# A change to a kernel

A Trainium2 kernel in Tile for eight cores. Each change is traced through the code before it is run; then its result is given, and at the end why.

## The inputs

From the reference program:

~~~python
kernel_name = 'mk_flamingo_gated_d2_seqx_r4_94df68'
~~~

The reference program's inputs, by name, type and shape, before any split over the cores:

~~~text
x: bfloat16 [8, 512, 256]
ctx_1024: bfloat16 [8, 512, 256]
g_xattn: bfloat16 [2]
g_ffn: bfloat16 [2]
L0_xattn_Wq: bfloat16 [256, 256]
L0_xattn_Wk: bfloat16 [256, 256]
L0_xattn_Wv: bfloat16 [256, 256]
L0_ffn_router_weight: bfloat16 [64, 256]
L0_ffn_expert_bias: bfloat16 [64]
L0_ffn_w1: bfloat16 [64, 256, 128]
L0_ffn_w2: bfloat16 [64, 128, 256]
L0_ffn_sw1: bfloat16 [512, 256]
L0_ffn_sw2: bfloat16 [256, 512]
L1_xattn_Wq: bfloat16 [256, 256]
L1_xattn_bq: bfloat16 [256]
L1_xattn_Wk: bfloat16 [256, 256]
L1_xattn_bk: bfloat16 [256]
L1_xattn_Wv: bfloat16 [256, 256]
L1_xattn_bv: bfloat16 [256]
L1_xattn_Wo: bfloat16 [256, 256]
L1_ffn_Wg: bfloat16 [8, 256]
L1_ffn_W1: bfloat16 [8, 704, 256]
L1_ffn_W2: bfloat16 [8, 256, 704]
L1_ffn_W3: bfloat16 [8, 704, 256]
~~~

## The kernel

This version passes the check below.

~~~python
from contextlib import ExitStack
import concourse.bass as bass
from concourse import mybir
F32 = mybir.dt.float32
BF = mybir.dt.bfloat16
HF = mybir.dt.float16
ALU = mybir.AluOpType
ACT = mybir.ActivationFunctionType
AX = mybir.AxisListType
GROUPS = [list(range(8))]
NT = 4
CAP = 96
def input_shard_spec():
    c8 = ("core_a", "core_b", "hbm")
    return {
        "x": (c8, None, None),
        "ctx_1024": (c8, None, None),
        "L1_ffn_W1": (c8, None, None),
        "L1_ffn_W2": (c8, None, None),
        "L1_ffn_W3": (c8, None, None),
    }
def kernel(tc, ins, outs):
    nc = tc.nc
    out = outs[0]
    ins = {k: v[:] for k, v in ins.items()}
    V, S, G, PE = nc.vector, nc.scalar, nc.gpsimd, nc.tensor
    pid = nc.vector.partition_id()
    with (
        tc.sbuf_pool(name="const", bufs=1) as cp,
        tc.sbuf_pool(name="work", bufs=2) as wp,
        tc.psum_pool(name="ps", bufs=2) as pp,
        tc.psum_pool(name="acc", bufs=4) as ap_,
        ExitStack() as late,
    ):
        def ps(shape=None, dt=F32):
            t = pp.tile([128, 2, 512], F32, name="ps", tag="ps")
            return t
        def acc():
            return ap_.tile([128, 512], F32, name="acc", tag="acc")
        def acc1():
            return ap_.tile([128, 1, 512], F32, name="acc", tag="acc")
        moe0 = ExitStack()
        mp = moe0.enter_context(tc.sbuf_pool(name="moe0", bufs=1, side="right"))
        pre = ExitStack()
        rp = pre.enter_context(tc.sbuf_pool(name="pre", bufs=1, side="right"))
        xb = cp.tile([128, NT, 256], BF, name="xb")
        nc.sync.dma_start(out=xb[:], in_=ins["x"][0].rearrange("(i p) d -> p i d", p=128))
        cb = cp.tile([128, NT, 256], BF, name="cb")
        nc.scalar.dma_start(out=cb[:], in_=ins["ctx_1024"][0].rearrange("(i p) d -> p i d", p=128))
        def load_k(name):
            t = cp.tile([128, 2, 256], BF, name=name)
            nc.sync.dma_start(out=t[:], in_=ins[name].rearrange("(p k) e -> p k e", k=2))
            return t
        def load_n(name, eng):
            t = cp.tile([128, 2, 256], BF, name=name)
            eng.dma_start(out=t[:], in_=ins[name].rearrange("(t p) e -> p t e", p=128))
            return t
        wk0 = load_k("L0_xattn_Wk")
        wq0 = load_k("L0_xattn_Wq")
        wv0 = load_k("L0_xattn_Wv")
        gx = cp.tile([128, 4], F32, name="gx")
        gb = cp.tile([128, 4], BF, name="gb")
        nc.scalar.dma_start(out=gb[:, 0:2], in_=ins["g_xattn"].unsqueeze(0).to_broadcast([128, 2]))
        nc.scalar.dma_start(out=gb[:, 2:4], in_=ins["g_ffn"].unsqueeze(0).to_broadcast([128, 2]))
        w1e = rp.tile([128, 6, 256], BF, name="w1e")
        w3e = rp.tile([128, 6, 256], BF, name="w3e")
        for t, nm in ((w1e, "L1_ffn_W1"), (w3e, "L1_ffn_W3")):
            nc.scalar.dma_start(out=t[:, 0:5, :], in_=ins[nm][0, 0:640, :].rearrange("(t p) d -> p t d", p=128))
            nc.scalar.dma_start(out=t[0:64, 5, :], in_=ins[nm][0, 640:704, :])
        w2e = rp.tile([128, 2, 704], BF, name="w2e")
        nc.scalar.dma_start(out=w2e[:], in_=ins["L1_ffn_W2"][0].rearrange("(t p) h -> p t h", p=128))
        rw = cp.tile([64, 256], BF, name="rw")
        nc.sync.dma_start(out=rw[:], in_=ins["L0_ffn_router_weight"])
        ebias = cp.tile([128, 64], BF, name="ebias")
        nc.sync.dma_start(out=ebias[:], in_=ins["L0_ffn_expert_bias"].unsqueeze(0).to_broadcast([128, 64]))
        sw1 = mp.tile([128, 4, 256], BF, name="sw1")
        nc.sync.dma_start(out=sw1[:], in_=ins["L0_ffn_sw1"].rearrange("(t p) d -> p t d", p=128))
        sw2 = mp.tile([128, 2, 512], BF, name="sw2")
        nc.sync.dma_start(out=sw2[:], in_=ins["L0_ffn_sw2"].rearrange("(t p) f -> p t f", p=128))
        wq1 = load_n("L1_xattn_Wq", nc.scalar)
        wk1 = load_n("L1_xattn_Wk", nc.scalar)
        wv1 = load_n("L1_xattn_Wv", nc.scalar)
        wo1 = load_n("L1_xattn_Wo", nc.scalar)
        wg1 = cp.tile([8, 256], BF, name="wg1")
        nc.scalar.dma_start(out=wg1[:], in_=ins["L1_ffn_Wg"])
        bqp = cp.tile([128, 4], BF, name="bqp")
        bkp = cp.tile([128, 4], BF, name="bkp")
        G.memset(bqp[:], 0.0)
        G.memset(bkp[:], 0.0)
        for j in range(4):
            G.memset(bkp[32 * j:32 * j + 1, :], 1.0)
        with nc.allow_non_contiguous_dma("small bias"):
            for j in range(4):
                for t, nm in ((bqp, "L1_xattn_bq"), (bkp, "L1_xattn_bk")):
                    nc.sync.dma_start(
                        out=t[32 * j + 1:32 * j + 17, :],
                        in_=ins[nm].rearrange("(t j m) -> j m t", j=4, m=16)[j],
                    )
        bvb = cp.tile([128, 256], BF, name="bvb")
        nc.sync.dma_start(out=bvb[:], in_=ins["L1_xattn_bv"].unsqueeze(0).to_broadcast([128, 256]))
        def load_chunk(c):
            s = slice(8 * c, 8 * c + 8)
            w1c = mp.tile([128, 8, 2, 128], BF, name="w1c", tag="w1c", bufs=4)
            w2c = mp.tile([128, 8, 256], BF, name="w2c", tag="w2c", bufs=4)
            nc.sync.dma_start(out=w1c[:], in_=ins["L0_ffn_w1"][s].rearrange("e (p k) f -> p e k f", k=2))
            nc.sync.dma_start(out=w2c[:], in_=ins["L0_ffn_w2"][s].rearrange("e f h -> f e h"))
            return w1c, w2c
        identf = cp.tile([128, 128], F32, name="identf")
        G.memset(identf[:], 1.0)
        G.affine_select(identf[:], identf[:], pattern=[[-1, 128]], compare_op=ALU.is_equal, fill=0.0, base=0, channel_multiplier=1)
        ident = cp.tile([128, 128], BF, name="ident")
        V.tensor_copy(ident[:], identf[:])
        identh = cp.tile([128, 128], HF, name="identh")
        V.tensor_copy(identh[:], identf[:])
        cmask = cp.tile([128, 128], F32, name="cmask")
        G.memset(cmask[:], 0.0)
        G.affine_select(cmask[:], cmask[:], pattern=[[-1, 128]], compare_op=ALU.is_ge, fill=-1e30, base=0, channel_multiplier=1)
        upper = cp.tile([128, 128], BF, name="upper")
        G.memset(upper[:], 1.0)
        G.affine_select(upper[:], upper[:], pattern=[[1, 128]], compare_op=ALU.is_gt, fill=0.0, base=0, channel_multiplier=-1)
        onesb = cp.tile([128, 128], BF, name="onesb")
        G.memset(onesb[:], 1.0)
        before = cp.tile([128, 8, 8], F32, name="before")
        G.memset(before[:], 1.0)
        G.affine_select(before[:], before[:], pattern=[[1, 8], [-1, 8]], compare_op=ALU.is_gt, fill=0.0, base=0, channel_multiplier=0)
        mhalf = cp.tile([128, NT], F32, name="mhalf")
        G.memset(mhalf[:], -0.5)
        S.activation(gx[:], gb[:], ACT.Tanh)
        def transpose_to(dst, src, m, k=128, dt=BF, eng=None):
            p = ps()
            if dt == BF:
                pv = p[:].bitcast(BF) if hasattr(p[:], "bitcast") else p[:]
                pv = pv.rearrange("p a b -> p (a b)")[0:m, 0:k]
                PE.transpose(pv, src, ident[0:k, 0:k])
            else:
                pv = p[:].rearrange("p a b -> p (a b)")[0:m, 0:k]
                PE.transpose(pv, src, identf[0:k, 0:k])
            (eng or V).tensor_copy(dst, pv) if eng is not S else S.copy(dst, pv)
        def ps_bf(p):
            return p[:].rearrange("p a b -> p (a b)").bitcast(BF)
        ctxT = cp.tile([128, 2, 512], BF, name="ctxT")
        for k in range(2):
            p = acc1()
            pv = ps_bf(p)
            for i in range(NT):
                PE.transpose(pv[:, i * 128:(i + 1) * 128], cb[:, i, k::2], ident[:])
            V.tensor_copy(ctxT[:, k, :], pv[:, 0:512])
        wpk = rp.tile([128, 4352], BF, name="wpk")
        G.memset(wpk[:, 2816 + 5 * 256:], 0.0)
        wall = cp.tile([128, 8, 4352], BF, name="wall")
        for m, src in enumerate((w1e, w3e)):
            for k in range(2):
                p = acc1()
                pv = ps_bf(p)
                for t in range(6):
                    r = 128 if t < 5 else 64
                    PE.transpose(pv[:, t * 128:t * 128 + r], src[0:r, t, k::2], ident[0:r, 0:r])
                S.copy(wpk[:, m * 1408 + k * 704:m * 1408 + (k + 1) * 704], pv[:, 0:704])
        for t in range(6):
            r = 128 if t < 5 else 64
            p = acc1()
            pv = ps_bf(p)
            for dt_ in range(2):
                PE.transpose(pv[0:r, dt_ * 128:(dt_ + 1) * 128], w2e[:, dt_, t * 128:t * 128 + r], ident[:])
            S.copy(wpk[0:r, 2816 + t * 256:2816 + (t + 1) * 256], pv[0:r, 0:256])
        with tc.collective(replica_groups=GROUPS, shared_outs=[wall[:]], sems=1, stream="w") as cc:
            inc = cc.remote_dma_broadcast_einops(wall[:], wpk[:], remote_sem=cc.sems[0], repeat="R p f -> S p R f")
            cc.wait_inc(cc.sems[0], inc, acquire=[wall[:]])
        xr = cp.tile([128, NT, 256], F32, name="xr")
        V.tensor_copy(xr[:], xb[:])
        def layernorm():
            xn = wp.tile([128, NT, 256], F32, name="xn", tag="xn", bufs=1)
            mv = wp.tile([128, NT, 2], F32, name="mv", tag="mv")
            rs = wp.tile([128, NT], F32, name="rs", tag="rs")
            st = wp.tile([128, NT, 6], F32, name="st", tag="st")
            for i in range(NT):
                V.bn_stats(st[:, i, :], xr[:, i, :])
                V.bn_aggr(mv[:, i, :], st[:, i, :])
            V.tensor_scalar(rs[:], mv[:, :, 1], 1e-5, None, op0=ALU.add)
            G.tensor_tensor(rs[:], rs[:], mhalf[:], op=ALU.pow)
            for i in range(NT):
                V.tensor_scalar(xn[:, i, :], xr[:, i, :], mv[:, i, 0:1], rs[:, i:i + 1], op0=ALU.subtract, op1=ALU.mult)
            return xn
        def ln_transposed(name, lo=False, pool=cp):
            xn = layernorm()
            hi = pool.tile([128, 2, 512], HF, name=name)
            low = pool.tile([128, 2, 512], HF, name=name + "l") if lo else None
            for k in range(2):
                p = acc1()
                pf = p[:, 0, :]
                for i in range(NT):
                    PE.transpose(pf[:, i * 128:(i + 1) * 128], xn[:, i, k::2], identf[:])
                S.copy(hi[:, k, :], pf)
                if lo:
                    V.tensor_tensor(low[:, k, :], pf, hi[:, k, :], op=ALU.subtract)
            return hi, low
        kT = rp.tile([128, 2, 512], HF, name="kT0")
        for e in range(2):
            p = acc1()
            for k in range(2):
                PE.matmul(p[:, 0, :], wk0[:, k, e * 128:(e + 1) * 128], ctxT[:, k, :], start=k == 0, stop=k == 1)
            S.copy(kT[:, e, :], p[:, 0, :])
        v0 = rp.tile([128, NT, 256], HF, name="v0")
        for i in range(NT):
            p = acc1()
            for k in range(2):
                PE.matmul(p[:, 0, 0:256], ctxT[:, k, i * 128:(i + 1) * 128], wv0[:, k, :], start=k == 0, stop=k == 1)
            V.tensor_copy(v0[:, i, :], p[:, 0, 0:256])
        xT, _ = ln_transposed("xT0")
        qT = rp.tile([128, 2, 512], HF, name="qT0")
        for e in range(2):
            p = acc1()
            for k in range(2):
                PE.matmul(p[:, 0, :], wq0[:, k, e * 128:(e + 1) * 128], xT[:, k, :], start=k == 0, stop=k == 1)
            S.copy(qT[:, e, :], p[:, 0, :])
        for i in range(NT):
            n = (i + 1) * 128
            p = ps()
            sc = p[:, 0, 0:n]
            for e in range(2):
                PE.matmul(sc, qT[:, e, i * 128:n], kT[:, e, 0:n], start=e == 0, stop=e == 1)
            V.tensor_tensor(p[:, 0, n - 128:n], p[:, 0, n - 128:n], cmask[:], op=ALU.add)
            nm = wp.tile([128, 1], F32, name="nm", tag="nm")
            V.reduce_max(nm[:], sc, axis=AX.X)
            V.tensor_scalar(nm[:], nm[:], -0.0625, None, op0=ALU.mult)
            pr = wp.tile([128, 512], HF, name="pr", tag="pr")
            rsum = wp.tile([128, 1], F32, name="rsum", tag="rsum")
            S.activation(pr[:, 0:n], sc, ACT.Exp, bias=nm[:], scale=0.0625, accum_out=rsum[:])
            pt = acc1()
            ptv = ps_bf(pt).bitcast(HF)
            for j in range(i + 1):
                PE.transpose(ptv[:, j * 128:(j + 1) * 128], pr[:, j * 128:(j + 1) * 128], identh[:])
            pT = wp.tile([128, 512], HF, name="pT", tag="pT")
            V.tensor_copy(pT[:, 0:n], ptv[:, 0:n])
            o = acc()
            for j in range(i + 1):
                PE.matmul(o[:, 0:256], pT[:, j * 128:(j + 1) * 128], v0[:, j, :], start=j == 0, stop=j == i)
            rg = wp.tile([128, 1], F32, name="rg", tag="rg")
            V.reciprocal(rg[:], rsum[:])
            V.tensor_tensor(rg[:], rg[:], gx[:, 0:1], op=ALU.mult)
            V.scalar_tensor_tensor(xr[:, i, :], o[:, 0:256], rg[:], xr[:, i, :], op0=ALU.mult, op1=ALU.add)
        pre.close()
        gp = moe0.enter_context(tc.sbuf_pool(name="gate", bufs=1, side="right", reuse_waits="tile"))
        def transposed_weight(name, src, pad_cols):
            n = 512 if pad_cols else 256
            t = cp.tile([128, 2, n], BF, name=name)
            if pad_cols:
                G.memset(t[:], 0.0)
            for k in range(2):
                p = acc1()
                pv = ps_bf(p)
                for r in range(2):
                    PE.transpose(pv[:, r * 128:(r + 1) * 128], src[:, r, k::2], ident[:])
                if pad_cols:
                    dst = t[:, k, :].rearrange("p (h m) -> p h m", m=32)[:, :, 1:17]
                    V.tensor_copy(dst, pv[:, 0:256].rearrange("p (h m) -> p h m", m=16))
                else:
                    V.tensor_copy(t[:, k, :], pv[:, 0:256])
            return t
        def small_T(name, src, n):
            t = cp.tile([128, 2, n], BF, name=name)
            p = acc1()
            pv = ps_bf(p)
            for k in range(2):
                PE.transpose(pv[:, k * n:(k + 1) * n], src[:, k::2], ident[0:n, 0:n])
            V.tensor_copy(t[:], pv[:, 0:2 * n].rearrange("p (k n) -> p k n", k=2))
            return t
        rwT = small_T("rwT", rw, 64)
        wgT = small_T("wgT", wg1, 8)
        sw1T = cp.tile([128, 2, 512], BF, name="sw1T")
        for k in range(2):
            p = acc1()
            pv = ps_bf(p)
            for t in range(4):
                PE.transpose(pv[:, t * 128:(t + 1) * 128], sw1[:, t, k::2], ident[:])
            V.tensor_copy(sw1T[:, k, :], pv[:, 0:512])
        sw2T = cp.tile([128, 4, 256], BF, name="sw2T")
        for f in range(4):
            p = acc1()
            pv = ps_bf(p)
            for r in range(2):
                PE.transpose(pv[:, r * 128:(r + 1) * 128], sw2[:, r, f * 128:(f + 1) * 128], ident[:])
            V.tensor_copy(sw2T[:, f, :], pv[:, 0:256])
        hT, hTl = ln_transposed("xT1", lo=True)
        cw = cp.tile([128, NT, 64], F32, name="cw")
        sel = cp.tile([128, NT, 64], BF, name="sel")
        for i in range(NT):
            p = acc1()
            lg = p[:, 0, 0:64]
            q = 0
            for a in (hT, hTl):
                for k in range(2):
                    PE.matmul(lg, a[:, k, i * 128:(i + 1) * 128], rwT[:, k, :], start=q == 0, stop=q == 3)
                    q += 1
            sg = wp.tile([128, 64], F32, name="sg", tag="sg")
            S.activation(sg[:], lg, ACT.Sigmoid)
            sb = wp.tile([128, 64], F32, name="sb", tag="sb")
            V.tensor_tensor(sb[:], sg[:], ebias[:], op=ALU.add)
            m8 = wp.tile([128, 8], F32, name="m8", tag="m8")
            V.max(m8[:], sb[:])
            V.tensor_scalar(sel[:, i, :], sb[:], m8[:, 5:6], None, op0=ALU.is_ge)
            tot = wp.tile([128, 1], F32, name="tot", tag="tot")
            V.scalar_tensor_tensor(cw[:, i, :], sb[:], m8[:, 5:6], sg[:], op0=ALU.is_ge, op1=ALU.mult, accum_out=tot[:])
            V.tensor_scalar(tot[:], tot[:], 1e-20, None, op0=ALU.add)
            V.reciprocal(tot[:], tot[:])
            V.tensor_scalar(cw[:, i, :], cw[:, i, :], tot[:], None, op0=ALU.mult)
        cnt = cp.tile([128, 64], F32, name="cnt")
        p = acc1()
        for i in range(NT):
            PE.matmul(p[:, 0, 0:64], onesb[:], sel[:, i, :], start=i == 0, stop=i == NT - 1)
        V.tensor_copy(cnt[:], p[:, 0, 0:64])
        cnts = mp.tile([128, 8, 64], F32, name="cnts")
        with tc.collective(replica_groups=GROUPS, shared_outs=[cnts[:]], sems=1, stream="c") as cc:
            inc = cc.remote_dma_broadcast_einops(cnts[:], cnt[:], remote_sem=cc.sems[0], repeat="R p f -> S p R f")
            cc.wait_inc(cc.sems[0], inc, acquire=[cnts[:]])
        wqT = transposed_weight("wqT", wq1, True)
        wkT = transposed_weight("wkT", wk1, True)
        wvT = transposed_weight("wvT", wv1, False)
        wop = cp.tile([128, 2, 16, 32], BF, name="wop")
        G.memset(wop[:], 0.0)
        V.tensor_copy(wop[:, :, :, 0:16], wo1[:].rearrange("p t (h m) -> p t h m", m=16))
        woT = cp.tile([128, 4, 256], BF, name="woT")
        for t in range(4):
            p = acc1()
            pv = ps_bf(p)
            for r in range(2):
                PE.transpose(pv[:, r * 128:(r + 1) * 128], wop[:, r, 4 * t:4 * t + 4, :].rearrange("p h m -> p (h m)"), ident[:])
            V.tensor_copy(woT[:, t, :], pv[:, 0:256])
        k1T = cp.tile([128, 4, 512], HF, name="k1T")
        for t in range(4):
            p = acc1()
            for k in range(2):
                PE.matmul(p[:, 0, :], wkT[:, k, t * 128:(t + 1) * 128], ctxT[:, k, :], start=k == 0, stop=k == 1)
            V.tensor_scalar(k1T[:, t, :], p[:, 0, :], bkp[:, t:t + 1], None, op0=ALU.add)
        va = cp.tile([128, NT, 16, 32], HF, name="va")
        G.memset(va[:], 0.0)
        for i in range(NT):
            p = acc1()
            for k in range(2):
                PE.matmul(p[:, 0, 0:256], ctxT[:, k, i * 128:(i + 1) * 128], wvT[:, k, :], start=k == 0, stop=k == 1)
            V.tensor_tensor(va[:, i, :, 0:16], p[:, 0, 0:256].rearrange("p (h m) -> p h m", m=16), bvb[:].rearrange("p (h m) -> p h m", m=16), op=ALU.add)
        bef = cp.tile([128, 8, 1], F32, name="bef")
        V.tensor_copy(bef[:], before[:, bass.ds(pid, 1), :].rearrange("p a r -> p r a"))
        prod = mp.tile([128, 8, 64], F32, name="prod")
        V.tensor_tensor(prod[:], cnts[:], bef[:].to_broadcast([128, 8, 64]), op=ALU.mult)
        room = cp.tile([128, 64], F32, name="room")
        V.tensor_reduce(room[:], prod[:].rearrange("p r e -> p e r"), axis=AX.X, op=ALU.add)
        V.tensor_scalar(room[:], room[:], -1.0, float(CAP), op0=ALU.mult, op1=ALU.add)
        cwT = cp.tile([64, 512], HF, name="cwT")
        pT_ = ps()
        for i in range(NT):
            p = acc1()
            for j in range(i + 1):
                PE.matmul(p[:, 0, 0:64], upper[:] if j == i else onesb[:], sel[:, j, :], start=j == 0, stop=j == i)
            ok = wp.tile([128, 64], F32, name="ok", tag="ok")
            V.tensor_tensor(ok[:], p[:, 0, 0:64], room[:], op=ALU.is_lt)
            V.tensor_tensor(cw[:, i, :], cw[:, i, :], ok[:], op=ALU.mult)
            PE.transpose(pT_[0:64, 0, i * 128:(i + 1) * 128], cw[:, i, :], identf[:])
        V.tensor_copy(cwT[:], pT_[0:64, 0, :])
        cwd = nc.dram_tensor("cwd", [64, 512], HF, kind="Internal")[:]
        nc.sync.dma_start(out=cwd[:, :], in_=cwT[:])
        accs = [acc() for _ in range(NT)]
        hs = mp.tile([128, 4, 512], HF, name="hs")
        for f2 in range(2):
            p = ps()
            for a in range(2):
                f = 2 * f2 + a
                for k in range(2):
                    PE.matmul(p[:, a, :], sw1T[:, k, f * 128:(f + 1) * 128], hT[:, k, :], start=k == 0, stop=k == 1)
            S.activation(hs[:, 2 * f2:2 * f2 + 2, :], p[:], ACT.Gelu_apprx_tanh)
        for i in range(NT):
            for f in range(4):
                PE.matmul(accs[i][:, 0:256], hs[:, f, i * 128:(i + 1) * 128], sw2T[:, f, :], start=f == 0, stop=False)
        for e2 in range(32):
            if e2 % 4 == 0:
                w1c, w2c = load_chunk(e2 // 4)
                gt = gp.tile([128, 8, 512], HF, name="gt", tag="gt", bufs=2)
                nc.sync.dma_start(out=gt[:], in_=cwd[8 * (e2 // 4):8 * (e2 // 4) + 8, :].unsqueeze(0).to_broadcast([128, 8, 512]))
            p = ps()
            for a in range(2):
                for k in range(2):
                    PE.matmul(p[:, a, :], w1c[:, 2 * (e2 % 4) + a, k, :], hT[:, k, :], start=k == 0, stop=k == 1)
            hm = wp.tile([128, 2, 512], HF, name="hm", tag="hm")
            S.activation(hm[:], p[:], ACT.Gelu_apprx_tanh)
            hg = wp.tile([128, 2, 512], HF, name="hg", tag="hg")
            V.tensor_tensor(hg[:], hm[:], gt[:, 2 * (e2 % 4):2 * (e2 % 4) + 2, :], op=ALU.mult)
            for a in range(2):
                for i in range(NT):
                    PE.matmul(accs[i][:, 0:256], hg[:, a, i * 128:(i + 1) * 128], w2c[:, 2 * (e2 % 4) + a, :], start=False, stop=e2 == 31 and a == 1)
        for i in range(NT):
            V.scalar_tensor_tensor(xr[:, i, :], accs[i][:, 0:256], gx[:, 2:3], xr[:, i, :], op0=ALU.mult, op1=ALU.add)
        moe0.close()
        lp = late.enter_context(tc.sbuf_pool(name="late", bufs=1, side="right", reuse_waits="tile"))
        aT, _ = ln_transposed("xT2", pool=lp)
        q1T = lp.tile([128, 4, 512], HF, name="q1T")
        for t in range(4):
            p = ps()
            for k in range(2):
                PE.matmul(p[:, 0, :], wqT[:, k, t * 128:(t + 1) * 128], aT[:, k, :], start=k == 0, stop=k == 1)
            V.tensor_scalar(q1T[:, t, :], p[:, 0, :], bqp[:, t:t + 1], 0.25, op0=ALU.add, op1=ALU.mult)
        oT = lp.tile([128, 4, 512], HF, name="oT")
        lim = lp.tile([128, 4, 2], F32, name="lim")
        def attention():
            def scores(t, kt, a):
                p = ps()
                for b in range(2):
                    j = 2 * a + b
                    PE.matmul(p[:, b, :], k1T[32 * j:32 * j + 32, t, kt * 128:(kt + 1) * 128], q1T[32 * j:32 * j + 32, t, :], start=True, stop=True, tile_position=(32 * j, 0))
                return p
            def weigh(O, L, t, kt, e):
                for j in range(4):
                    PE.matmul(O[32 * j:32 * j + 32, :], va[:, kt, 4 * t + j, :], e[:, j, :], start=kt == 0, stop=kt == NT - 1, tile_position=(0, 32 * j))
                for j in range(4):
                    PE.matmul(L[32 * j:32 * j + 32, :], onesb[:, 0:32], e[:, j, :], start=kt == 0, stop=kt == NT - 1, tile_position=(0, 32 * j))
                if kt == NT - 1:
                    V.tensor_reduce(lim[:, t, 0:1], L[:], axis=AX.X, op=ALU.min)
                    V.tensor_reduce(lim[:, t, 1:2], L[:], axis=AX.X, op=ALU.max)
                    rl = lp.tile([128, 512], F32, name="rl", tag="rl", bufs=2)
                    for hf in range(2):
                        cs = slice(256 * hf, 256 * hf + 256)
                        V.reciprocal(rl[:, cs], L[:, cs])
                        V.tensor_tensor(oT[:, t, cs], O[:, cs], rl[:, cs], op=ALU.mult)
            todo = []
            for t in range(4):
                O = acc()
                L = acc()
                for kt in range(NT):
                    e = lp.tile([128, 4, 512], BF, name="pe", tag="pe", bufs=3)
                    for a in range(2):
                        p = scores(t, kt, a)
                        S.activation(e[:, 2 * a:2 * a + 2, :], p[:], ACT.Exp)
                    todo.append((O, L, t, kt, e))
                    if len(todo) > 1:
                        weigh(*todo.pop(0))
            weigh(*todo.pop(0))
        attention()
        okv = lp.tile([128, 4, 2], F32, name="okv")
        V.tensor_scalar(okv[:, :, 0], lim[:, :, 0], 1e-25, None, op0=ALU.is_ge)
        V.tensor_scalar(okv[:, :, 1], lim[:, :, 1], 1e30, None, op0=ALU.is_le)
        oks = lp.tile([128, 1], F32, name="oks")
        V.tensor_reduce(oks[:], okv[:].rearrange("p a b -> p (a b)"), axis=AX.X, op=ALU.add)
        okb = lp.tile([128, 1], BF, name="okb")
        V.tensor_copy(okb[:], oks[:])
        p = acc1()
        PE.matmul(p[0:1, 0, 0:1], okb[:], onesb[:, 0:1], start=True, stop=True)
        oki = lp.tile([1, 1], mybir.dt.int32, name="oki")
        V.tensor_copy(oki[:], p[0:1, 0, 0:1])
        okr = nc.values_load(oki[0:1, 0:1], min_val=0, max_val=1024)
        with tc.If(okr < 1024):
            for t in range(4):
                for i in range(NT):
                    nmx = lp.tile([128, 4, 32], F32, name="nmx", tag="nmx", bufs=2)
                    V.memset(nmx[:], 0.0)
                    for a in range(2):
                        p = ps()
                        for b in range(2):
                            j = 2 * a + b
                            PE.matmul(p[:, b, :], q1T[32 * j:32 * j + 32, t, i * 128:(i + 1) * 128], k1T[32 * j:32 * j + 32, t, :], start=True, stop=True, tile_position=(32 * j, 0))
                        V.tensor_reduce(nmx[:, 2 * a:2 * a + 2, 0], p[:], axis=AX.X, op=ALU.max)
                    V.tensor_scalar(nmx[:, :, 0], nmx[:, :, 0], -1.0, None, op0=ALU.mult)
                    p = acc1()
                    PE.transpose(p[:, 0, 0:128], nmx[:].rearrange("p a b -> p (a b)"), identf[:])
                    V.tensor_tensor(q1T[:, t, i * 128:(i + 1) * 128], q1T[:, t, i * 128:(i + 1) * 128], p[:, 0, 0:128], op=ALU.add)
            attention()
        for i in range(NT):
            o = acc()
            for t in range(4):
                PE.matmul(o[:, 0:256], oT[:, t, i * 128:(i + 1) * 128], woT[:, t, :], start=t == 0, stop=t == 3)
            V.scalar_tensor_tensor(xr[:, i, :], o[:, 0:256], gx[:, 1:2], xr[:, i, :], op0=ALU.mult, op1=ALU.add)
        fT, fTl = ln_transposed("xT3", lo=True, pool=lp)
        cg = lp.tile([128, NT, 8], F32, name="cg")
        for i in range(NT):
            p = ps()
            lg = p[:, 0, 0:8]
            q = 0
            for a in (fT, fTl):
                for k in range(2):
                    PE.matmul(lg, a[:, k, i * 128:(i + 1) * 128], wgT[:, k, :], start=q == 0, stop=q == 3)
                    q += 1
            m8 = wp.tile([128, 8], F32, name="m8b", tag="m8")
            lgs = wp.tile([128, 8], F32, name="lgs", tag="lgs")
            V.tensor_copy(lgs[:], lg)
            V.max(m8[:], lgs[:])
            nm = wp.tile([128, 1], F32, name="nm1", tag="nm")
            V.tensor_scalar(nm[:], m8[:, 0:1], -1.0, None, op0=ALU.mult)
            sm = wp.tile([128, 1], F32, name="sm", tag="rsum")
            ex = wp.tile([128, 8], F32, name="ex", tag="ex")
            S.activation(ex[:], lgs[:], ACT.Exp, bias=nm[:], accum_out=sm[:])
            V.reciprocal(sm[:], sm[:])
            V.tensor_scalar(ex[:], ex[:], sm[:], None, op0=ALU.mult)
            tot = wp.tile([128, 1], F32, name="tot1", tag="tot")
            V.scalar_tensor_tensor(cg[:, i, :], lgs[:], m8[:, 1:2], ex[:], op0=ALU.is_ge, op1=ALU.mult, accum_out=tot[:])
            V.tensor_scalar(tot[:], tot[:], 1e-20, None, op0=ALU.add)
            V.reciprocal(tot[:], tot[:])
            V.tensor_tensor(tot[:], tot[:], gx[:, 3:4], op=ALU.mult)
            V.tensor_scalar(cg[:, i, :], cg[:, i, :], tot[:], None, op0=ALU.mult)
        for e in range(8):
            hgs = lp.tile([128, 6, 512], BF, name="hgs", tag="hgs", bufs=2)
            for t in range(6):
                r = 128 if t < 5 else 64
                p = ps()
                for m in range(2):
                    for k in range(2):
                        c0 = m * 1408 + k * 704 + t * 128
                        PE.matmul(p[0:r, m, :], wall[:, e, c0:c0 + r], fT[:, k, :], start=k == 0, stop=k == 1)
                s1 = lp.tile([128, 512], BF, name="s1", tag="s1", bufs=2)
                S.activation(s1[0:r, :], p[0:r, 0, :], ACT.Silu)
                V.tensor_tensor(hgs[0:r, t, :], s1[0:r, :], p[0:r, 1, :], op=ALU.mult)
            for i in range(NT):
                y = acc()
                for t in range(6):
                    r = 128 if t < 5 else 64
                    PE.matmul(y[:, 0:256], hgs[0:r, t, i * 128:(i + 1) * 128], wall[0:r, e, 2816 + t * 256:2816 + (t + 1) * 256], start=t == 0, stop=t == 5)
                V.scalar_tensor_tensor(xr[:, i, :], y[:, 0:256], cg[:, i, e:e + 1], xr[:, i, :], op0=ALU.mult, op1=ALU.add)
        xo = lp.tile([128, NT, 256], BF, name="xo")
        every = [lp.tile([128, 8, 256], BF, name=f"every{i}") for i in range(NT)]
        with tc.collective(replica_groups=GROUPS, shared_outs=[t[:] for t in every], sems=NT, stream="o") as cc:
            incs = []
            for i in range(NT):
                V.tensor_copy(xo[:, i, :], xr[:, i, :])
                incs.append(cc.remote_dma_broadcast_einops(every[i][:], xo[:, i, :], remote_sem=cc.sems[i], repeat="R p f -> S p R f"))
            for i in range(NT):
                cc.wait_inc(cc.sems[i], incs[i], acquire=[every[i][:]])
        for i in range(NT):
            (nc.sync if i % 2 else nc.scalar).dma_start(out=out[:, i * 128:(i + 1) * 128, :].rearrange("r p d -> p r d"), in_=every[i][:])
~~~

## The check

Each version is built for the chip and then run in the instruction-level simulator with its race detector on. The run must end, and the outputs must be finite and agree with the reference within bounds. A version can fail by a data race, a semaphore race, a deadlock, NaN or inf, wrong values, a read of memory that it has not written, or a refusal by the build. The simulator fills memory that was never written with NaN and refuses most reads of bytes that still belong to an earlier tile. Tile gives a tile its slot at its first write; tiles of one tag take their slots in the order in which the code first writes them, while other ready work may be reordered; a deadlock over slots is found when the kernel is built.

## Change 1, to the kernel above

~~~diff
--- before.py
+++ after.py
@@ -1,12 +1,14 @@
 from contextlib import ExitStack
 import concourse.bass as bass
-from concourse import mybir
+from concourse import dve_ops, mybir
 F32 = mybir.dt.float32
 BF = mybir.dt.bfloat16
 HF = mybir.dt.float16
 ALU = mybir.AluOpType
 ACT = mybir.ActivationFunctionType
 AX = mybir.AxisListType
+I32 = mybir.dt.int32
+ET = mybir.EngineType
 GROUPS = [list(range(8))]
 NT = 4
 CAP = 96
@@ -123,6 +125,8 @@
         before = cp.tile([128, 8, 8], F32, name="before")
         G.memset(before[:], 1.0)
         G.affine_select(before[:], before[:], pattern=[[1, 8], [-1, 8]], compare_op=ALU.is_gt, fill=0.0, base=0, channel_multiplier=0)
+        low3 = cp.tile([128, NT, 8], I32, name="low3")
+        G.iota(low3[:], pattern=[[0, NT], [-1, 8]], base=7, channel_multiplier=0)
         mhalf = cp.tile([128, NT], F32, name="mhalf")
         G.memset(mhalf[:], -0.5)
         S.activation(gx[:], gb[:], ACT.Tanh)
@@ -157,12 +161,12 @@
                     PE.transpose(pv[:, t * 128:t * 128 + r], src[0:r, t, k::2], ident[0:r, 0:r])
                 S.copy(wpk[:, m * 1408 + k * 704:m * 1408 + (k + 1) * 704], pv[:, 0:704])
         for t in range(6):
-            r = 128 if t < 5 else 64
+            h0, r0 = (t * 128, 0) if t < 5 else (576, 64)
             p = acc1()
             pv = ps_bf(p)
             for dt_ in range(2):
-                PE.transpose(pv[0:r, dt_ * 128:(dt_ + 1) * 128], w2e[:, dt_, t * 128:t * 128 + r], ident[:])
-            S.copy(wpk[0:r, 2816 + t * 256:2816 + (t + 1) * 256], pv[0:r, 0:256])
+                PE.transpose(pv[:, dt_ * 128:(dt_ + 1) * 128], w2e[:, dt_, h0:h0 + 128], ident[:])
+            S.copy(wpk[r0:, 2816 + t * 256:2816 + (t + 1) * 256], pv[r0:, 0:256])
         with tc.collective(replica_groups=GROUPS, shared_outs=[wall[:]], sems=1, stream="w") as cc:
             inc = cc.remote_dma_broadcast_einops(wall[:], wpk[:], remote_sem=cc.sems[0], repeat="R p f -> S p R f")
             cc.wait_inc(cc.sems[0], inc, acquire=[wall[:]])
@@ -181,8 +185,10 @@
             for i in range(NT):
                 V.tensor_scalar(xn[:, i, :], xr[:, i, :], mv[:, i, 0:1], rs[:, i:i + 1], op0=ALU.subtract, op1=ALU.mult)
             return xn
-        def ln_transposed(name, lo=False, pool=cp):
+        def ln_transposed(name, lo=False, pool=cp, rows=None):
             xn = layernorm()
+            if rows is not None:
+                S.copy(rows[:], xn[:])
             hi = pool.tile([128, 2, 512], HF, name=name)
             low = pool.tile([128, 2, 512], HF, name=name + "l") if lo else None
             for k in range(2):
@@ -467,57 +473,163 @@
             for t in range(4):
                 PE.matmul(o[:, 0:256], oT[:, t, i * 128:(i + 1) * 128], woT[:, t, :], start=t == 0, stop=t == 3)
             V.scalar_tensor_tensor(xr[:, i, :], o[:, 0:256], gx[:, 1:2], xr[:, i, :], op0=ALU.mult, op1=ALU.add)
-        fT, fTl = ln_transposed("xT3", lo=True, pool=lp)
-        cg = lp.tile([128, NT, 8], F32, name="cg")
-        for i in range(NT):
-            p = ps()
-            lg = p[:, 0, 0:8]
+        slots = lp.tile([128, 1024], F32, name="slots")
+        G.iota(slots[:], pattern=[[1, 1024]], base=0, channel_multiplier=0, allow_small_or_imprecise_dtypes=True)
+        slot_id = lp.tile([128, 1024], HF, name="slot_id")
+        G.tensor_copy(slot_id[:], slots[:])
+        xgT = lp.tile([128, 2, 1536], BF, name="xgT")
+        G.memset(xgT[:, :, 1024:], 0.0)
+        yT = lp.tile([128, 2, 1536], BF, name="yT")
+        xn3 = lp.tile([128, NT, 256], HF, name="xn3")
+        fT, fTl = ln_transposed("xT3", lo=True, pool=lp, rows=xn3)
+        lgs = lp.tile([128, NT, 8], F32, name="lgs")
+        p = acc1()
+        for i in range(NT):
             q = 0
             for a in (fT, fTl):
                 for k in range(2):
-                    PE.matmul(lg, a[:, k, i * 128:(i + 1) * 128], wgT[:, k, :], start=q == 0, stop=q == 3)
+                    PE.matmul(p[:, 0, 8 * i:8 * i + 8], a[:, k, i * 128:(i + 1) * 128], wgT[:, k, :], start=q == 0, stop=q == 3)
                     q += 1
-            m8 = wp.tile([128, 8], F32, name="m8b", tag="m8")
-            lgs = wp.tile([128, 8], F32, name="lgs", tag="lgs")
-            V.tensor_copy(lgs[:], lg)
-            V.max(m8[:], lgs[:])
-            nm = wp.tile([128, 1], F32, name="nm1", tag="nm")
-            V.tensor_scalar(nm[:], m8[:, 0:1], -1.0, None, op0=ALU.mult)
-            sm = wp.tile([128, 1], F32, name="sm", tag="rsum")
-            ex = wp.tile([128, 8], F32, name="ex", tag="ex")
-            S.activation(ex[:], lgs[:], ACT.Exp, bias=nm[:], accum_out=sm[:])
-            V.reciprocal(sm[:], sm[:])
-            V.tensor_scalar(ex[:], ex[:], sm[:], None, op0=ALU.mult)
-            tot = wp.tile([128, 1], F32, name="tot1", tag="tot")
-            V.scalar_tensor_tensor(cg[:, i, :], lgs[:], m8[:, 1:2], ex[:], op0=ALU.is_ge, op1=ALU.mult, accum_out=tot[:])
-            V.tensor_scalar(tot[:], tot[:], 1e-20, None, op0=ALU.add)
-            V.reciprocal(tot[:], tot[:])
-            V.tensor_tensor(tot[:], tot[:], gx[:, 3:4], op=ALU.mult)
-            V.tensor_scalar(cg[:, i, :], cg[:, i, :], tot[:], None, op0=ALU.mult)
+        V.tensor_copy(lgs[:], p[:, 0, 0:32].rearrange("p (i e) -> p i e", e=8))
+        key = lp.tile([128, NT, 8], I32, name="key")
+        V.tensor_scalar(key[:], lgs[:].bitcast(I32), -8, None, op0=ALU.bitwise_and)
+        V.tensor_tensor(key[:], key[:], low3[:], op=ALU.bitwise_or)
+        keyf = key[:].bitcast(F32)
+        top = lp.tile([128, NT, 8], F32, name="top")
+        for i in range(NT):
+            V.max(top[:, i, :], keyf[:, i, :])
+        sel1 = lp.tile([128, NT, 8], F32, name="sel1")
+        V.tensor_tensor(sel1[:], keyf, top[:, :, 1:2].to_broadcast([128, NT, 8]), op=ALU.is_ge)
+        selb = lp.tile([128, 2, NT, 8], BF, name="selb")
+        V.tensor_copy(selb[:, 0], sel1[:])
+        pre1 = lp.tile([128, NT, 8], F32, name="pre1")
+        V.memset(pre1[:], 0.0)
+        for e in range(1, 8):
+            V.tensor_tensor(pre1[:, :, e:e + 1], pre1[:, :, e - 1:e], sel1[:, :, e - 1:e], op=ALU.add)
+        V.tensor_copy(selb[:, 1], pre1[:])
+        pc = acc1()
+        for g in range(2):
+            for i in range(NT):
+                PE.matmul(pc[:, 0, 8 * g:8 * g + 8], onesb[:], selb[:, g, i, :], start=i == 0, stop=i == NT - 1)
+        cnti = lp.tile([128, 16], I32, name="cnti")
+        V.tensor_scalar(cnti[:, 0:8], pc[:, 0, 0:8], 1.0, None, op0=ALU.max)
+        V.tensor_copy(cnti[:, 8:16], pc[:, 0, 8:16])
+        pl = acc1()
+        for i in range(NT):
+            o = pl[:, 0, 8 * i:8 * i + 8]
+            for j in range(NT):
+                PE.matmul(o, onesb[:], selb[:, 1, j, :], start=j == 0, stop=False)
+            for j in range(i + 1):
+                PE.matmul(o, upper[:] if j == i else onesb[:], selb[:, 0, j, :], start=False, stop=j == i)
+        place = lp.tile([128, NT, 8], F32, name="place")
+        V.scalar_tensor_tensor(place[:], pl[:, 0, 0:32].rearrange("p (i e) -> p i e", e=8), 1.0, sel1[:], op0=ALU.add, op1=ALU.mult)
+        sa = lp.tile([128, NT], F32, name="sa")
+        sb_ = lp.tile([128, NT], F32, name="sb_")
+        V.tensor_reduce(sa[:], place[:], axis=AX.X, op=ALU.max)
+        V.tensor_reduce(sb_[:], place[:], axis=AX.X, op=ALU.add)
+        isa_ = lp.tile([128, NT, 8], F32, name="isa")
+        V.tensor_tensor(isa_[:], place[:], sa[:].unsqueeze(2).to_broadcast([128, NT, 8]), op=ALU.is_equal)
+        V.tensor_tensor(sb_[:], sb_[:], sa[:], op=ALU.subtract)
+        V.tensor_scalar(sb_[:], sb_[:], -1.0, None, op0=ALU.add)
+        V.tensor_scalar(sa[:], sa[:], -1.0, None, op0=ALU.add)
+        ex = lp.tile([128, NT, 8], F32, name="ex")
+        big = lp.tile([128, NT], F32, name="big")
+        V.tensor_reduce(big[:], lgs[:], axis=AX.X, op=ALU.max)
+        V.tensor_tensor(ex[:], lgs[:], big[:].unsqueeze(2).to_broadcast([128, NT, 8]), op=ALU.subtract)
+        S.activation(ex[:], ex[:], ACT.Exp)
+        sm = lp.tile([128, NT], F32, name="sm")
+        V.tensor_reduce(sm[:], ex[:], axis=AX.X, op=ALU.add)
+        V.reciprocal(sm[:], sm[:])
+        V.tensor_tensor(ex[:], ex[:], sm[:].unsqueeze(2).to_broadcast([128, NT, 8]), op=ALU.mult)
+        V.tensor_tensor(ex[:], ex[:], sel1[:], op=ALU.mult)
+        tot = lp.tile([128, NT], F32, name="tot1")
+        V.tensor_reduce(tot[:], ex[:], axis=AX.X, op=ALU.add)
+        V.tensor_tensor(isa_[:], isa_[:], ex[:], op=ALU.mult)
+        wa = lp.tile([128, NT], F32, name="wa")
+        wb = lp.tile([128, NT], F32, name="wb")
+        V.tensor_reduce(wa[:], isa_[:], axis=AX.X, op=ALU.add)
+        V.tensor_tensor(wb[:], tot[:], wa[:], op=ALU.subtract)
+        V.tensor_scalar(tot[:], tot[:], 1e-20, None, op0=ALU.add)
+        V.reciprocal(tot[:], tot[:])
+        V.tensor_scalar(tot[:], tot[:], gx[:, 3:4], None, op0=ALU.mult)
+        V.tensor_tensor(wa[:], wa[:], tot[:], op=ALU.mult)
+        V.tensor_tensor(wb[:], wb[:], tot[:], op=ALU.mult)
+        ohw = lp.tile([128, NT, 1024], HF, name="ohw")
+        oh = lp.tile([128, NT, 1024], HF, name="oh")
+        for i in range(NT):
+            ob = lp.tile([128, 1024], HF, name="ob", tag="ob", bufs=2)
+            V.tensor_scalar(ohw[:, i, :], slot_id[:], sa[:, i:i + 1], wa[:, i:i + 1], op0=ALU.is_equal, op1=ALU.mult)
+            V.tensor_scalar(ob[:], slot_id[:], sb_[:, i:i + 1], wb[:, i:i + 1], op0=ALU.is_equal, op1=ALU.mult)
+            V.tensor_tensor(ohw[:, i, :], ohw[:, i, :], ob[:], op=ALU.add)
+            V.tensor_scalar(oh[:, i, :], ohw[:, i, :], 0.0, None, op0=ALU.not_equal)
+        for h in range(2):
+            p = ps()
+            for k in range(2):
+                for i in range(NT):
+                    PE.matmul(p[:, k, :], xn3[:, i, k::2], oh[:, i, h * 512:(h + 1) * 512], start=i == 0, stop=i == NT - 1)
+            S.copy(xgT[:, :, h * 512:(h + 1) * 512], p[:])
+        back = lp.tile([128, 8, 512], HF, name="back")
+        for s_ in range(8):
+            p = acc1()
+            pv = ps_bf(p).bitcast(HF)
+            for i in range(NT):
+                PE.transpose(pv[:, i * 128:(i + 1) * 128], ohw[:, i, s_ * 128:(s_ + 1) * 128], identh[:])
+            V.tensor_copy(back[:, s_, :], pv[:, 0:512])
+        def reg(col, engines, hi):
+            return nc.values_load(
+                cnti[0:1, col:col + 1], engines=engines, min_val=0, max_val=hi,
+                skip_runtime_bounds_check_because="counts of 512 tokens, two experts each",
+            )
+        hgs_ = [lp.tile([128, 6, 512], BF, name=f"hgs{b}") for b in range(2)]
+        s1_ = [lp.tile([128, 512], BF, name=f"s1{b}") for b in range(2)]
+        xe_ = [lp.tile([128, 2, 512], BF, name=f"xe{b}") for b in range(2)]
         for e in range(8):
-            hgs = lp.tile([128, 6, 512], BF, name="hgs", tag="hgs", bufs=2)
+            n = reg(e, [ET.PE, ET.Activation, ET.DVE], 512)
+            off = reg(8 + e, [ET.DVE], 1024)
+            rp, ra, rv = (g.shape_register(e % 2) for g in (PE, S, V))
+            for g, x in ((PE, rp), (S, ra), (V, rv)):
+                g.move_shape([x], [[(1, n)]])
+            xe = xe_[e % 2]
+            V.tensor_copy(xe[:], xgT[:, :, bass.ds(off, 512)])
+            hgs = hgs_[e % 2]
             for t in range(6):
-                r = 128 if t < 5 else 64
+                h0 = t * 128 if t < 5 else 576
                 p = ps()
                 for m in range(2):
                     for k in range(2):
-                        c0 = m * 1408 + k * 704 + t * 128
-                        PE.matmul(p[0:r, m, :], wall[:, e, c0:c0 + r], fT[:, k, :], start=k == 0, stop=k == 1)
-                s1 = lp.tile([128, 512], BF, name="s1", tag="s1", bufs=2)
-                S.activation(s1[0:r, :], p[0:r, 0, :], ACT.Silu)
-                V.tensor_tensor(hgs[0:r, t, :], s1[0:r, :], p[0:r, 1, :], op=ALU.mult)
-            for i in range(NT):
+                        c0 = m * 1408 + k * 704 + h0
+                        PE.matmul(p[:, m, :].shape_from_register(rp), wall[:, e, c0:c0 + 128], xe[:, k, :].shape_from_register(rp), start=k == 0, stop=k == 1)
+                s1 = s1_[t % 2]
+                S.activation(s1[:, :].shape_from_register(ra), p[:, 0, :].shape_from_register(ra), ACT.Silu)
+                V.custom_op(
+                    dve_ops.TENSOR_MUL_SAT, out=hgs[:, t, :].shape_from_register(rv), in0=s1[:, :].shape_from_register(rv),
+                    in1=p[:, 1, :].shape_from_register(rv), s0=3.3e38, s1=-3.3e38,
+                )
+            for d in range(2):
                 y = acc()
                 for t in range(6):
-                    r = 128 if t < 5 else 64
-                    PE.matmul(y[:, 0:256], hgs[0:r, t, i * 128:(i + 1) * 128], wall[0:r, e, 2816 + t * 256:2816 + (t + 1) * 256], start=t == 0, stop=t == 5)
-                V.scalar_tensor_tensor(xr[:, i, :], y[:, 0:256], cg[:, i, e:e + 1], xr[:, i, :], op0=ALU.mult, op1=ALU.add)
+                    c0 = 2816 + t * 256 + d * 128
+                    PE.matmul(y[:].shape_from_register(rp), wall[:, e, c0:c0 + 128], hgs[:, t, :].shape_from_register(rp), start=t == 0, stop=t == 5)
+                V.tensor_copy(yT[:, d, bass.ds(off, 512)], y[:])
+        accs1 = [acc() for _ in range(NT)]
+        for s_ in range(8):
+            p = ps()
+            pv = ps_bf(p)
+            for d in range(2):
+                PE.transpose(pv[:, d * 128:(d + 1) * 128], yT[:, d, s_ * 128:(s_ + 1) * 128], ident[:])
+            yr = lp.tile([128, 256], BF, name="yr", tag="yr", bufs=4)
+            if s_ % 2:
+                S.copy(yr[:], pv[:, 0:256])
+            else:
+                V.tensor_copy(yr[:], pv[:, 0:256])
+            for i in range(NT):
+                PE.matmul(accs1[i][:, 0:256], back[:, s_, i * 128:(i + 1) * 128], yr[:], start=s_ == 0, stop=s_ == 7)
         xo = lp.tile([128, NT, 256], BF, name="xo")
         every = [lp.tile([128, 8, 256], BF, name=f"every{i}") for i in range(NT)]
         with tc.collective(replica_groups=GROUPS, shared_outs=[t[:] for t in every], sems=NT, stream="o") as cc:
             incs = []
             for i in range(NT):
-                V.tensor_copy(xo[:, i, :], xr[:, i, :])
+                V.tensor_tensor(xo[:, i, :], accs1[i][:, 0:256], xr[:, i, :], op=ALU.add)
                 incs.append(cc.remote_dma_broadcast_einops(every[i][:], xo[:, i, :], remote_sem=cc.sems[i], repeat="R p f -> S p R f"))
             for i in range(NT):
                 cc.wait_inc(cc.sems[i], incs[i], acquire=[every[i][:]])
~~~

### Trace

1. The diff, in order.
 - Imports: `dve_ops`, `I32`, `ET`.
 - `low3`, a [128, 4, 8] I32 constant in `cp`, filled by `G.iota`.
 - The W2 packing loop: trip 5 takes columns 576..703 and writes partitions 64..127 of `wpk`; the other trips are as before.
 - `ln_transposed` gains `rows`, written by `S.copy(rows[:], xn[:])`.
 - The dense router and expert loop become routing by slot. New `lp` tiles include `slots`, `slot_id`, `xgT`, `yT`, `xn3`, `ohw`, `oh`, `ob`, `back`, `hgs_`, `s1_`, `xe_` and `yr`. Counts are loaded into registers, and shapes come from registers.
 - The output copy becomes an add of `accs1[i]` and `xr`.

2. W2 packing. Trip 0 has h0 = 0, r0 = 0; trip 4 has h0 = 512, r0 = 0; trip 5 has h0 = 576, r0 = 64. Trip 5 transposes hidden rows 576..703 and writes only partitions 64..127, which are rows 640..703. Partitions 0..63 of block 5 keep the zeros of `G.memset(wpk[:, 2816 + 5 * 256:], 0.0)`. The expert loop uses h0 = 576 for t = 5, so `hgs` partitions 0..63 repeat rows 576..639, and zero weights cancel them. For m = 1, k = 1 the slice is 1408 + 704 + 576 = 2688 to 2816, which ends exactly at W3's end. The layout agrees.

3. Top two. `key` clears three low bits and ors in 7 - e, so the eight keys of a token differ. `is_ge` against the second of `V.max` then selects exactly two experts. `pre1[e]` counts selected experts below e for that token; summed over 512 tokens it is the offset of expert e. `cnti[:, 0:8]` is at least 1 and `cnti[:, 8:16]` is at most 1024. Both operands of `selb` are at most 2, exact in BF.

4. Slots. `pl` adds the offset and the strict prefix count; each group of eight columns finishes before the next group's `start`, so cleared bits harm no open sum. `place` is slot + 1 where selected and zero elsewhere. `sa` is the larger, `sb_` the rest, and 1 is subtracted from each. Slots reach 1023, exact in fp16. `xgT` is read at off..off+511, at most 1535; columns 1024..1535 are cleared by `G.memset` and 0..1023 come from `S.copy`. Bounds and first writers close.

5. PSUM under register shapes. `p` and `hgs` are written and read over the same n columns. But `y[:].shape_from_register(rp)` writes n columns while `V.tensor_copy(yT[:, d, bass.ds(off, 512)], y[:])` reads all 512. With n = 128, columns 128..511 of that `acc` slot hold an earlier tile's data. The later expert overwrites the resulting junk in `yT`, and the final transposes read only slots 0..1023, so values may survive. The read itself is nonetheless of bytes that `y` never wrote. This is a runtime fault candidate, of kind G.

6. Space: does `late` still fit beside `cp` and `wp`? The growth is large, so the bytes per partition are added. `cp`: `wall` is 8 * 4352 * 2 = 69632. `xb`, `cb` 4096; seven loaded weights 7168; `rw`, `ebias`, `wg1`, `bvb` 1664; identities, masks, `onesb`, `before` 2304; `ctxT` 2048; `xr` 4096; `rwT`, `wgT` 288; `sw1T`, `sw2T` 4096; `xT1` and its low part 4096; `cw`, `sel`, `cnt` 1792; `wqT`, `wkT`, `wvT`, `wop`, `woT` 9216; `k1T`, `va` 8192; `room`, `cwT`, `xT0` 3328. That gives 122016, small tiles aside.

7. `wp` at two buffers: `xn` 4096 (one buffer), `pr` and `pT` 4096, `hm` and `hg` 8192, `sg`, `sb`, `ok` 1536. That gives 17920, so `cp` and `wp` hold 139936.

8. `lp` after the change. The attention part remains: `xT2` 2048, `q1T` 4096, `oT` 4096, `rl` 4096, `pe` 12288, `nmx` 1024, together 27648. Routing: `slots` 4096, `slot_id` 2048, `xgT` 6144, `yT` 6144, `xn3` 2048, `xT3` with its low part 4096, together 24576. One-hots: `ohw` 8192, `oh` 8192, `ob` 4096, `back` 8192, together 28672. Experts: `hgs_` 12288, `s1_` 2048, `xe_` 4096, `yr` 2048, together 20480. Output: `xo` 2048 and four `every` of 4096, together 18432. The sum is 119808, before the small tiles.

9. Total: 139936 + 119808 = 259744 bytes. The Trainium skill's SBUF page gives 224 KiB active per partition, 229376 bytes, and about 208 KiB, 212992, after descriptor scratch. The excess is 46752 bytes over the usable size and 30368 over the active size.

10. Is the counting method sound against the passing version? There, `late` held 27648 + 4096 + 12288 + 2048 + 18432 = 64512, and 139936 + 64512 = 204448, which fits. The expert phase held `mp` 45056 and `gt` 16384, total 201376, which also fits. The same count passes both, so no constant disagrees.

11. Could the new tiles share bytes? `moe0.close()` already returned the right side before `late` opens, and `pre` closed earlier. Within `lp` the names are distinct; without `offset=`, only equal tags share slots, and `ob` and `yr` are already counted by their buffers. `pe`, `rl` and `q1T` stay in the same pool, open until the end. No printed line closes `lp` or moves a tile out before `every` is made, so the excess stands.

12. Weighing. The routing arithmetic and W2 packing hold. The wide read of `y` is a fault only in a run, whereas the SBUF excess is certain and independent of the schedule, met while slots are laid out. The forecast is that the build refuses the kernel for lack of SBUF space.

Verdict before the run: the build refuses it (chance of passing: 8 in 100).

### Result

The version was refused by the build.

~~~text
ValueError: Not enough space for pool "late" with 118.5625 kb per partition, max_allocated=0 in MemoryType.SB. There was 70.25 kb per partition left
Pool allocated at kernel.py:443
~~~

## Trying a fix

Steps 8 to 11 found it: pool "late" asks 118.5625 kb with 70.25 kb left, because attention, routing, expert and output tiles stay open together. Closing pools between these phases supplies 48.3125 kb. Step 5's wide read of `y` also needs initialised columns.

~~~diff
--- before.py
+++ after.py
@@ -474,11 +474,15 @@
                 PE.matmul(o[:, 0:256], oT[:, t, i * 128:(i + 1) * 128], woT[:, t, :], start=t == 0, stop=t == 3)
             V.scalar_tensor_tensor(xr[:, i, :], o[:, 0:256], gx[:, 1:2], xr[:, i, :], op0=ALU.mult, op1=ALU.add)
+        late.close()
+        kp = late.enter_context(tc.sbuf_pool(name="keep", bufs=1, side="right", reuse_waits="tile"))
+        route = ExitStack()
+        lp = route.enter_context(tc.sbuf_pool(name="route", bufs=1, side="right", reuse_waits="tile"))
         slots = lp.tile([128, 1024], F32, name="slots")
         G.iota(slots[:], pattern=[[1, 1024]], base=0, channel_multiplier=0, allow_small_or_imprecise_dtypes=True)
         slot_id = lp.tile([128, 1024], HF, name="slot_id")
         G.tensor_copy(slot_id[:], slots[:])
-        xgT = lp.tile([128, 2, 1536], BF, name="xgT")
+        xgT = kp.tile([128, 2, 1536], BF, name="xgT")
         G.memset(xgT[:, :, 1024:], 0.0)
-        yT = lp.tile([128, 2, 1536], BF, name="yT")
+        yT = kp.tile([128, 2, 1536], BF, name="yT")
         xn3 = lp.tile([128, NT, 256], HF, name="xn3")
         fT, fTl = ln_transposed("xT3", lo=True, pool=lp, rows=xn3)
@@ -512,5 +516,5 @@
             for i in range(NT):
                 PE.matmul(pc[:, 0, 8 * g:8 * g + 8], onesb[:], selb[:, g, i, :], start=i == 0, stop=i == NT - 1)
-        cnti = lp.tile([128, 16], I32, name="cnti")
+        cnti = kp.tile([128, 16], I32, name="cnti")
         V.tensor_scalar(cnti[:, 0:8], pc[:, 0, 0:8], 1.0, None, op0=ALU.max)
         V.tensor_copy(cnti[:, 8:16], pc[:, 0, 8:16])
@@ -569,5 +573,5 @@
                     PE.matmul(p[:, k, :], xn3[:, i, k::2], oh[:, i, h * 512:(h + 1) * 512], start=i == 0, stop=i == NT - 1)
             S.copy(xgT[:, :, h * 512:(h + 1) * 512], p[:])
-        back = lp.tile([128, 8, 512], HF, name="back")
+        back = kp.tile([128, 8, 512], HF, name="back")
         for s_ in range(8):
             p = acc1()
@@ -581,4 +585,6 @@
                 skip_runtime_bounds_check_because="counts of 512 tokens, two experts each",
             )
+        route.close()
+        lp = late.enter_context(tc.sbuf_pool(name="ffn", bufs=1, side="right", reuse_waits="tile"))
         hgs_ = [lp.tile([128, 6, 512], BF, name=f"hgs{b}") for b in range(2)]
         s1_ = [lp.tile([128, 512], BF, name=f"s1{b}") for b in range(2)]
@@ -608,4 +614,5 @@
             for d in range(2):
                 y = acc()
+                V.memset(y[:], 0.0)
                 for t in range(6):
                     c0 = 2816 + t * 256 + d * 128
~~~

The kept tiles take 20544 bytes. With routing the peak is below 54912, and with experts and output it is 59456, against 71936 available. The closed pools hold no tile read later, and `every` already landed on reused bytes in the passing version. The `memset` fills the columns of `y` that the matmuls leave. The remaining risk is a hidden fault in register shapes, the custom operation or dynamic offsets. Chance of passing: 66 in 100.

The patched version passed the check.

The run confirms that the split pools fit and that the patched version passes; it was not run on a chip. This cures the space fault. "supplies 48.3125 kb" names the shortage: the peak falls by 61952 bytes, 60.5 kb. Later tiles on reused bytes wait for earlier ones. No run tested `V.memset(y[:], 0.0)` alone, so neither its need nor its effect is proven.

## Why change 1 failed

The rule comes from the message: a pool must fit in what is left per partition, whatever the lifetimes of its tiles. Bytes come off that count where tiles leave the pool, shrink, take fewer buffers or share a tag. Closing a pool before the next one opens frees its bytes for the next. Before the change the same single pool held 64512 bytes of large tiles through attention, experts and output, and fitted, so leaving it open over all phases did no harm.

On a chip. The build refuses this version, so no program exists and nothing reaches a chip.

The trace in hindsight. The forecast was right. Steps 8 to 11 decided it. Recounted, the sums in steps 6 to 10 hold; the message, 121408 bytes, exceeds step 8's figure by 1600 bytes, which the small tiles that it set aside account for at a 32-byte granule.

Step 5's fault candidate, `V.tensor_copy` reading all 512 columns of `y` after an n-column write, was never run without a cure: the failing version was not built, and the patched version clears `y` first. The refusal does not test steps 2 to 4. The pass of the patched version, which leaves that arithmetic as it was, agrees with them.

To carry over. When a change adds a phase's tiles to a pool that an earlier phase still holds open, add up every tile of that pool over both phases, small ones included, against the bytes left per partition.
